# A change to a kernel

A Trainium2 kernel in Tile for eight cores. Each change is traced through the code before it is run; then its result is given, and at the end why.

## The inputs

From the reference program:

~~~python
kernel_name = 'mk_adaln_d1_jaxref_r8_40161d'
_drawn_inputs = setup_float32
def setup_float32(seed: int=0):
    np.random.seed(seed)
    _w = jnp.asarray
    def _L0_attn_setup():
        import jax, jax.numpy as jnp
        import numpy as np
        B, L, E, H = (4, 128, 128, 16)
        D = E // H
        SPARSITY = 0.4
        NEG_INF = jnp.float32(-1e+30)
        key = jax.random.key(0)
        ks = jax.random.split(key, 8)
        s = 0.02
        return {'hidden_states': jax.random.normal(ks[0], (B, L, E), jnp.float32), 'qkv_w': jax.random.normal(ks[1], (3 * E, E), jnp.float32) * s, 'qkv_b': jax.random.normal(ks[2], (3 * E,), jnp.float32) * s, 'r_w1': jax.random.normal(ks[3], (E // 4, E), jnp.float32) * s, 'r_b1': jax.random.normal(ks[4], (E // 4,), jnp.float32) * s, 'r_w2': jax.random.normal(ks[5], (H, E // 4), jnp.float32) * s, 'r_b2': jax.random.normal(ks[6], (H,), jnp.float32) * s}
    _L0_attn_in = _L0_attn_setup()
    def _L0_ffn_setup():
        import jax, jax.numpy as jnp
        import numpy as np
        B, T, D, E = (4, 128, 128, 8)
        HD = 4 * D
        key = jax.random.key(0)
        k1, k2, k3, k4 = jax.random.split(key, 4)
        std = 0.5 * D ** (-0.5)
        bound = 3.0 ** 0.5 * std
        x = jax.random.normal(k1, (B, T, D), dtype=jnp.float32)
        router_w = jax.random.normal(k2, (E, D), dtype=jnp.float32) * 0.02
        expert_fc = jax.random.uniform(k3, (E, D, HD), dtype=jnp.float32, minval=-bound, maxval=bound)
        expert_proj = jax.random.normal(k4, (E, D, HD), dtype=jnp.float32) * 0.02
        return {'x': x, 'router_w': router_w, 'expert_fc': expert_fc, 'expert_proj': expert_proj}
    _L0_ffn_in = _L0_ffn_setup()
    _L0_c = _w((lambda *s: np.random.randn(*s).astype(np.float32) * 0.05)(1, 128))
    _L0_wmod = _w((lambda *s: np.random.randn(*s).astype(np.float32) * 0.05)(128, 6 * 128) * 128 ** (-0.5))
    _d = {'L0_attn_hidden_states': _L0_attn_in['hidden_states'], 'L0_attn_qkv_w': _L0_attn_in['qkv_w'], 'L0_attn_qkv_b': _L0_attn_in['qkv_b'], 'L0_attn_r_w1': _L0_attn_in['r_w1'], 'L0_attn_r_b1': _L0_attn_in['r_b1'], 'L0_attn_r_w2': _L0_attn_in['r_w2'], 'L0_attn_r_b2': _L0_attn_in['r_b2'], 'L0_ffn_router_w': _L0_ffn_in['router_w'], 'L0_ffn_expert_fc': _L0_ffn_in['expert_fc'], 'L0_ffn_expert_proj': _L0_ffn_in['expert_proj'], 'L0_c': _L0_c, 'L0_wmod': _L0_wmod}
    _x0 = _d['L0_attn_hidden_states']
    _d['L0_attn_hidden_states'] = jax.random.normal(jax.random.fold_in(jax.random.key(0), 1), (1, 2048, 128), dtype=_x0.dtype)
    del _x0
    return _d
def setup_float32(seed=0):
    import zlib
    import numpy as np
    out = dict(_drawn_inputs(seed))
    spreads = {}
    factors = {'L0_attn_qkv_w': 8.0,
     'L0_attn_qkv_b': 8.0,
     'L0_attn_r_w1': 8.0,
     'L0_attn_r_b1': 8.0,
     'L0_attn_r_w2': 8.0}
    for name, (base, spread) in spreads.items():
        noise = np.random.default_rng([zlib.crc32(name.encode()), seed]).standard_normal(out[name].shape)
        drawn = base * np.exp(spread * noise) if base else spread * noise
        out[name] = jnp.asarray(drawn.astype(out[name].dtype))
    for name, factor in factors.items():
        out[name] = (out[name] * factor).astype(out[name].dtype)
    return out
def setup_inputs():
    return {k: jnp.asarray(v).astype(jnp.bfloat16) for k, v in setup_float32(0).items()}
~~~

## The kernel

This version passes the check below. Parts that the changes do not touch are left out, as marked.

~~~python
from concourse import bass, mybir
from concourse.kernels.custom_comms.mesh import (
    tile_mesh_allgather_device,
    tile_mesh_alltoall_device,
)
FP = mybir.dt.float32
BF = mybir.dt.bfloat16
I32 = mybir.dt.int32
U32 = mybir.dt.uint32
OP = mybir.AluOpType
AF = mybir.ActivationFunctionType
AX = mybir.AxisListType
GROUPS = [list(range(8))]
K_KEEP = 819
SL = 126
NCH = 13
LIM = 70.0
NBIG = 32
CEPS = 3.0 / (1 << 13)
UNIT = 33.0 / (1 << 22)
STEPS = [UNIT * 4096, UNIT * 64, UNIT]
N_DVE = [1024, 984, 860]
def input_shard_spec():
    c8 = ("core_a", "core_b", "hbm")
    return {"L0_attn_r_w2": (c8, None), "L0_attn_r_b2": (c8,)}
def kernel(tc, ins, outs):
    nc = tc.nc
    V, A, G, T, SP = nc.vector, nc.scalar, nc.gpsimd, nc.tensor, nc.sync
    x_d = ins["L0_attn_hidden_states"]
    out_d = outs[0]
    with tc.sbuf_pool(name="sb", bufs=1) as sb:
        def st(shape, dt, name):
            return sb.tile(shape, dt, name=name, tag=name)
        pidx = st([128, 1], FP, "pidx")
        G.iota(pidx[:], pattern=[[0, 1]], base=0, channel_multiplier=1, allow_small_or_imprecise_dtypes=True)
        col = st([128, 128], FP, "col")
        G.iota(col[:], pattern=[[1, 128]], base=0, channel_multiplier=0, allow_small_or_imprecise_dtypes=True)
        x_sb = st([128, 16, 128], BF, "x_sb")
        xv = x_d[0].rearrange("(p t) d -> p t d", t=16)
        ccol = st([128, 1], BF, "ccol")
        A.dma_start(out=ccol[:], in_=ins["L0_c"].rearrange("o d -> d o"))
        for i in range(4):
            (SP, A)[i % 2].dma_start(out=x_sb[:, 4 * i : 4 * i + 4, :], in_=xv[:, 4 * i : 4 * i + 4, :])
        wmod = st([128, 768], BF, "wmod")
        SP.dma_start(out=wmod[:], in_=ins["L0_wmod"][:, :])
        w1row = st([32, 128], BF, "w1row")
# ... lines 47 to 52 left out
        b2 = st([128, 2], BF, "b2")
        SP.dma_start(out=b2[:], in_=ins["L0_attn_r_b2"].rearrange("(o h) -> o h", o=1).broadcast_to([128, 2]))
        pid = G.partition_id()
        wrow = st([48, 128], BF, "wrow")
# ... lines 57 to 61 left out
        G.dma_start(out=brow[:].rearrange("o (b r) -> o b r", b=3), in_=qkvb[:, :, bass.ds(pid * 16, 16)])
        xmy = st([128, 2, 128], BF, "xmy")
        G.dma_start(out=xmy[:].unsqueeze(2), in_=x_d[0].rearrange("(p u r) d -> p u r d", u=2, r=8)[:, :, bass.ds(pid, 1), :])
        wga = st([128, 2, 9], BF, "wga")
        G.memset(wga[:], 0.0)
        G.dma_start(out=wga[:, :, 0:8], in_=ins["L0_wmod"][:, bass.ds(pid * 16 + 256, 16)].rearrange("p (h k) -> p h k", h=2))
# ... lines 68 to 70 left out
        ms.__enter__()
        ident = st([128, 128], BF, "ident")
        V.tensor_scalar(ident[:], col[:], pidx[:], None, op0=OP.is_equal)
        nident = st([128, 128], BF, "nident")
        le = st([128, 128], BF, "le")
        tri = st([128, 128], BF, "tri")
        V.tensor_scalar(tri[:], col[:], pidx[:], None, op0=OP.is_gt)
        V.tensor_scalar(le[:], col[:], pidx[:], None, op0=OP.is_le)
        V.tensor_scalar(nident[:], col[:], pidx[:], -1.0, op0=OP.is_equal, op1=OP.mult)
        mhalf = st([128, 1], FP, "mhalf")
# ... lines 81 to 100 left out
        pjT = st([128, 4, 8, 128], BF, "pjT")
        offs = st([128, 3], FP, "offs")
        def constants_a():
            G.tensor_copy(bq_rep[:, :, 0:16], brow[:, 0:16].unsqueeze(1).broadcast_to([1, 4, 16]))
            G.tensor_copy(bkv_row[:], brow[:, 16:48].rearrange("p (v h d) -> p h v d", v=2, h=2))
            for i in range(2):
                G.tensor_copy(w2pad[32 * i : 32 * i + 32, i, :], w2T[32 * i : 32 * i + 32, :])
            G.tensor_copy(w2rep[:], w2pad[:].unsqueeze(3).broadcast_to([64, 2, 2, 64]))
            G.tensor_scalar(b2h[:, 0:2], b2[:], 0.5, None, op0=OP.mult)
            G.tensor_copy(b2h[0:64, 2:3], b2h[0:64, 0:1])
            G.tensor_copy(b2h[64:128, 2:3], b2h[64:128, 1:2])
            G.memset(pjT[0:1, 0, 0, 0:1], 0.0)
            G.memset(fc_sb[0:1, 0, 0:1], 0.0)
        ones = st([128, 128], BF, "ones")
        blk = st([128, 3, 128], BF, "blk")
        kc = st([128, 3, 3], FP, "kc")
        two = st([128, 1], FP, "two")
        c64 = st([128, 1], BF, "c64")
        pos4 = st([128, 4, 2, 16], FP, "pos4")
# ... lines 120 to 122 left out
        hrow = st([1, 6, 16], BF, "hrow")
        kvr = st([128, 2, 17, 16], BF, "kvr")
        rmask = st([128, 6, 16], BF, "rmask")
        cidx = st([128, 2, 7, 16], BF, "cidx")
# ... lines 127 to 134 left out
        def constants_b():
            G.tensor_scalar(idx64[:], pidx[:], 64.0, -64.0, op0=OP.is_ge, op1=OP.mult)
            G.tensor_tensor(idx64[:], idx64[:], pidx[:], op=OP.add)
            base = -1.0
            for q in range(3):
                G.tensor_scalar(offs[:, q : q + 1], idx64[:], STEPS[q], base, op0=OP.mult, op1=OP.add)
                base -= STEPS[q]
            for q in range(3):
                G.memset(kc[:, q, :], 2.0 * K_KEEP - (2048.0 - N_DVE[q]))
            G.memset(kc[0:64, :, 1:2], 1.0e9)
            G.memset(kc[64:128, :, 0:1], 1.0e9)
            G.memset(two[:], 2.0)
            G.memset(c64[:], 64.0)
            G.memset(locr[:], -1.0)
# ... lines 149 to 151 left out
            G.memset(hrow[:, 1:6:2, :], 63.0)
            G.memset(kvr[:, :, 16:17, :], 4.0)
            G.memset(blk[:], 0.0)
            for q, w in enumerate((4096.0, 64.0, 1.0)):
# ... lines 156 to 171 left out
        qT2 = [st([128, 2048], BF, f"qT2{h}") for h in range(2)]
        s_key = st([128, 2048], FP, "s_key")
        s3 = st([128, 3, 2, 16], FP, "s3")
        mod = st([128, 4], FP, "mod")
        wall = st([128, 88], BF, "wall")
# ... lines 177 to 179 left out
        kTs = [st([128, (KT0[i + 1] - KT0[i]) * SL], BF, f"kT{i}") for i in range(4)]
        def kt_of(c, lo=0, hi=SL):
            i = max(q for q in range(4) if KT0[q] <= c)
            o = (c - KT0[i]) * SL
            return kTs[i][:, o + lo : o + hi]
        wkq = st([128, 48], BF, "wkq")
        psx = tc.psum_pool(name="psx", bufs=1)
        pxp = psx.__enter__()
        with tc.psum_pool(name="psf", bufs=1) as pf:
            def ps(shape, dt, name, tag, bufs=1):
                return pf.tile(shape, dt, name=name, tag=tag, bufs=2 if tag in ("a", "t") else 1)
            pd = pxp.tile([128, 512], FP, name="pd", tag="p")
            def warm(n, src):
                for _ in range(n):
                    T.matmul(pd[:, 0 : src.shape[-1]], lhsT=ident[:], rhs=src, start=True, stop=True)
            th = st([128, 1], FP, "th")
            A.activation(th[:], ccol[:], AF.Tanh, scale=0.5)
# ... lines 197 to 200 left out
            def bn(t):
                V.bn_stats(stats[t // 8][:, t % 8, :], x_sb[:, t, :])
            def chain(g):
                s_, d_, v_, m_ = stats[g], dif[g], var[g], mean[g]
                V.tensor_tensor(d_[:], s_[:, :, 1], s_[:, :, 4], op=OP.subtract)
                V.tensor_tensor(m_[:], s_[:, :, 1], s_[:, :, 4], op=OP.add)
                yield
                V.tensor_tensor(v_[:], s_[:, :, 2], s_[:, :, 5], op=OP.add)
                V.tensor_tensor(d_[:], d_[:], d_[:], op=OP.mult)
                yield
                V.tensor_scalar(m_[:], m_[:], 0.5, None, op0=OP.mult)
                V.tensor_scalar(d_[:], d_[:], 0.25, 1e-5, op0=OP.mult, op1=OP.add)
                yield
# ... lines 214 to 219 left out
            def norm(t, eng):
                g, i = t // 8, t % 8
                o = xn[t // 4][:, t % 4, :]
                if eng is A:
                    A.activation(o, x_sb[:, t, :], AF.Identity, bias=nmr[g][:, i : i + 1], scale=rstd[g][:, i : i + 1])
                else:
                    eng.tensor_scalar(o, x_sb[:, t, :], mean[g][:, i : i + 1], rstd[g][:, i : i + 1], op0=OP.subtract, op1=OP.mult)
            pw1 = ps([128, 88], BF, "pw1", "a")
            pm = ps([128, 8], FP, "pm", "a")
            pzt = pxp.tile([128, 227], FP, name="pzt", tag="x")
            pkv = ps([128, 2, 512], FP, "pkv", "kv")
            warm(10, x_sb[:, 0:4, :].rearrange("p a b -> p (a b)"))
            for t in range(8):
# ... lines 233 to 243 left out
            next(ch)
            V.tensor_tensor(schl[:, 1:2], sc[:], schl[:, 0:1], op=OP.subtract)
            for n, k in enumerate((0, 1, 3, 4)):
                for u in range(2):
# ... lines 248 to 252 left out
            def tr(j):
                pts[j] = ps([128, 512], BF, "pt", "t")
                for i in range(4):
                    T.transpose(pts[j][:, 128 * i : 128 * i + 128], xn[j][:, i, :], ident[:])
            def ht(j):
                cs = slice(512 * j, 512 * j + 512)
                V.tensor_scalar(hT[:, cs], pts[j][:], mod[:, 1:2], mod[:, 0:1], op0=OP.mult, op1=OP.add)
            def hid(j):
                cs = slice(512 * j, 512 * j + 512)
                g, i = j // 2, j % 2
                if i == 0:
                    phs[g] = ps([64, 512], FP, "ph", "a")
                T.matmul(phs[g][32 * i : 32 * i + 32, :], lhsT=wall[:, 0:32], rhs=hT[:, cs], start=True, stop=True)
            def relu(g):
                A.activation(h1[:, g, :], phs[g][:], AF.Relu, bias=b1[:])
            def kq(j):
                for t in range(4 * j, 4 * j + 4):
                    T.matmul(pkv[:, t // 8, 48 * (t % 8) : 48 * (t % 8) + 48], lhsT=hT[:, 128 * t : 128 * t + 128], rhs=wkq[:], start=True, stop=True)
            def key(j):
                cs = slice(512 * j, 512 * j + 512)
                pz = pxp.tile([128, 512], FP, name="pz", tag="p") if j == 0 else ps([128, 512], FP, "pz", "a" if j == 1 else "t")
                T.matmul(pz[:], lhsT=w2rep[:, j % 2].rearrange("p a b -> p (a b)"), rhs=h1[:, j // 2, :], start=True, stop=True)
                A.activation(s_key[:, cs], pz[:], AF.Tanh, scale=0.5, bias=b2h[:, 2:3])
            def ktok(g):
                for k in range(4):
                    o = pzt[:, 16 * g : 16 * g + 16].rearrange("p (i k h) -> p i k h", i=2, k=4)[:, :, k, :]
                    T.matmul(o, lhsT=h1[:, g, 128 * k : 128 * k + 128], rhs=w2pad[:], start=True, stop=True)
            def biases():
                T.matmul(pzt[:, 32:33], lhsT=bq_rep[:].rearrange("p a b -> p (a b)"), rhs=onerow[:, 0:1], start=True, stop=True)
                T.matmul(pzt[:, 33:65], lhsT=onerow[:], rhs=bkv_row[:].rearrange("p a b c -> p (a b c)"), start=True, stop=True)
                T.matmul(pzt[:, 65:81], lhsT=onerow[:], rhs=brow[:, 0:16], start=True, stop=True)
                for u in range(2):
                    T.matmul(pzt[:, 81:99], lhsT=scb[:, u, :], rhs=wga[:].rearrange("p a b -> p (a b)"), start=u == 0, stop=u == 1)
                for u in range(2):
                    T.matmul(pzt[:, 99:227], lhsT=scb[:, u, :], rhs=wmod[:, 640:768], start=u == 0, stop=u == 1)
            def kvev(g):
                pv = pkv[:, g, 0:384].rearrange("p (t c) -> p t c", c=48)
                V.tensor_tensor(
                    kvr[:, :, 0:16, 8 * g : 8 * g + 8],
                    pv[:, :, 0:32].rearrange("p t (h c) -> p h c t", h=2),
                    bias[:, 1:33].rearrange("p (h c) -> p h c", h=2).unsqueeze(3).broadcast_to([128, 2, 16, 8]),
                    op=OP.add,
                )
                V.tensor_tensor(qtk[:, 8 * g : 8 * g + 8, :], pv[:, :, 32:48], bias[:, 33:49].unsqueeze(1).broadcast_to([128, 8, 16]), op=OP.add)
            norm(0, V)
            norm(1, A)
            norm(2, V)
            norm(3, A)
            tr(0)
            warm(1, x_sb[:, 0:4, :].rearrange("p a b -> p (a b)"))
            T.transpose(pw1[:, 0:32], w1row[:], ident[0:32, 0:32])
            T.transpose(pw1[:, 32:80], wrow[:], ident[0:48, 0:48])
            T.transpose(pw1[:, 80:88], rwrow[:], ident[0:8, 0:8])
            constants_a()
            SP.dma_start(out=zq[:].rearrange("p (k t) a b -> p k (t a b)", k=8), in_=zeros[:].unsqueeze(1).broadcast_to([128, 8, 256]))
            SP.dma_start(out=kbuf[:].rearrange("p c a b -> p (c a b)").rearrange("p (k f) -> p k f", k=8), in_=zeros[0:SL, 0:208].unsqueeze(1).broadcast_to([SL, 8, 208]))
            SP.dma_start(out=fc_sb[:], in_=ins["L0_ffn_expert_fc"].rearrange("e d h -> d e h"))
            SP.dma_start_transpose(out=pjT[:].rearrange("p j e d -> p j (e d)"), in_=ins["L0_ffn_expert_proj"].rearrange("e d h -> (e d) h"))
            G.tensor_copy(scb[:], schl[:].unsqueeze(2).broadcast_to([128, 2, 128]))
            for t in range(13, 16):
                bn(t)
            ch = chain(1)
            next(ch)
            V.tensor_tensor(mod[:], pm[:, 0:4], madd[:], op=OP.add)
            next(ch)
            norm(4, A)
            next(ch)
            norm(5, A)
# ... lines 321 to 336 left out
            warm(1, x_sb[:, 0:4, :].rearrange("p a b -> p (a b)"))
            norm(8, V)
            norm(10, V)
            ht(1)
            tr(2)
            hid(1)
            warm(2, x_sb[:, 0:4, :].rearrange("p a b -> p (a b)"))
            norm(12, V)
            norm(13, V)
            norm(14, V)
            norm(15, V)
            ht(2)
            tr(3)
            relu(0)
            hid(2)
            key(0)
            ht(3)
            hid(3)
            V.tensor_copy(bias[:], pzt[:, 32:227])
            relu(1)
            key(1)
            kq(0)
            kq(1)
            kvev(0)
            key(2)
            key(3)
            kq(2)
            kq(3)
            ktok(0)
            ktok(1)
            constants_b()
            graw = bias[:, 49:195]
            gsg = st([128, 146], FP, "gsg")
            gng = st([128, 146], FP, "gng")
            G.tensor_scalar(gsg[:], graw, 0.0, 2.0, op0=OP.is_ge, op1=OP.mult)
            G.tensor_scalar(gsg[:], gsg[:], -1.0, None, op0=OP.add)
            G.tensor_tensor(gng[:], graw, gsg[:], op=OP.mult)
            G.tensor_copy(wq_rep[:, :, 0:16], wall[:, 32:48].unsqueeze(1).broadcast_to([128, 4, 16]))
            sq = [st([128, 16, 2, 8], BF, "sqq"), st([128, 2, 8, 16], BF, "sqk")]
            s4 = [st([128, 16, 2, 4], FP, "sq4"), st([128, 2, 4, 16], FP, "sk4")]
            s2 = [st([128, 16, 2, 2], FP, "sq2"), st([128, 2, 2, 16], FP, "sk2")]
            qn = st([128, 16, 2], FP, "qn")
            kn = st([128, 2, 16], FP, "kn")
            def squares():
                for g in range(2):
                    ts = slice(8 * g, 8 * g + 8)
                    G.tensor_tensor(sq[0][:, ts].rearrange("p t h d -> p t (h d)"), qtk[:, ts], qtk[:, ts], op=OP.mult)
                G.tensor_tensor(s4[0][:], sq[0][:, :, :, 0:4], sq[0][:, :, :, 4:8], op=OP.add)
                G.tensor_tensor(s2[0][:], s4[0][:, :, :, 0:2], s4[0][:, :, :, 2:4], op=OP.add)
                G.tensor_tensor(qn[:], s2[0][:, :, :, 0], s2[0][:, :, :, 1], op=OP.add)
                G.tensor_tensor(sq[1][:], kvr[:, :, 0:8, :], kvr[:, :, 0:8, :], op=OP.mult)
                G.tensor_tensor(s4[1][:], sq[1][:, :, 0:4, :], sq[1][:, :, 4:8, :], op=OP.add)
                G.tensor_tensor(s2[1][:], s4[1][:, :, 0:2, :], s4[1][:, :, 2:4, :], op=OP.add)
                G.tensor_tensor(kn[:], s2[1][:, :, 0, :], s2[1][:, :, 1, :], op=OP.add)
            qm = st([128, 2], BF, "qm")
            qx = st([2, 1], FP, "qx")
            qd = st([2, 2], BF, "qd")
            qmax = st([128, 2], FP, "qmax")
            nbig = st([128, 2, 16], BF, "nbig")
            pqm = ps([2, 128], BF, "pqm", "t")
            pqb = ps([128, 2], FP, "pqb", "t")
            def queries_mm():
                pq = ps([128, 2, 512], FP, "pq", "kv")
                for k in range(2):
                    c0 = 1024 * len(pqs) + 512 * k
                    T.matmul(pq[:, k, :], lhsT=wq_rep[:].rearrange("p a b -> p (a b)"), rhs=hT[:, c0 : c0 + 512], start=True, stop=True)
                pqs.append(pq)
            def queries_ev(g):
                A.activation(qT[:, 1024 * g : 1024 * g + 1024], pqs[g][:].rearrange("p a b -> p (a b)"), AF.Identity, bias=bias[:, 0:1])
            pqs = []
            def warmx(n, w=512):
                for _ in range(n):
                    T.matmul(pd[:, 0:w], lhsT=ident[:], rhs=hT[:, 0:w], start=True, stop=True)
            accs = [ps([128, 1], FP, f"acc{q}", "a") for q in range(2)]
            pd = pxp.tile([128, 512], FP, name="pd", tag="p")
            accB = pxp.tile([128, 3, 2], FP, name="accB", tag="x")
            thr = offs[:, 0:1]
            for q in range(3):
                jv = st([128, N_DVE[q]], BF, f"jv{q}")
                ja = st([128, 2048 - N_DVE[q]], BF, f"ja{q}")
                cv = st([128, 1], FP, f"cv{q}")
                ca = st([128, 1], FP, f"ca{q}")
                V.scalar_tensor_tensor(jv[:], s_key[:, 0 : N_DVE[q]], thr, two[:].broadcast_to([128, N_DVE[q]]), op0=OP.is_ge, op1=OP.mult, accum_out=cv[:])
                A.activation(ja[:], s_key[:, N_DVE[q] : 2048], AF.Sign, bias=thr, scale=-1.0, accum_out=ca[:])
                if q == 0:
                    warmx(6)
                    kvev(1)
                    squares()
                    for h in range(2):
                        A.activation(s3[:, 1, h, :], pzt[:, h:32:2], AF.Tanh, scale=0.5, bias=b2h[:, h : h + 1])
                    G.tensor_copy(s3[:, 2], s3[:, 1])
                elif q == 1:
                    V.tensor_reduce(qm[:], qn[:].rearrange("p t h -> p h t"), axis=AX.X, op=OP.max)
                    T.transpose(pqm[:], qm[:], ident[:])
                else:
                    warmx(3)
                    T.matmul(pqb[:], lhsT=ones[0:2, :], rhs=qd[:], start=True, stop=True)
                    warmx(2)
                    V.tensor_tensor(kn[:], kn[:], pqb[:].unsqueeze(2).broadcast_to([128, 2, 16]), op=OP.mult)
                    V.tensor_scalar(nbig[:], kn[:], 8.0 * LIM * LIM, -4.0, op0=OP.is_le, op1=OP.mult)
                mk = st([128, 3], BF, f"mk{q}")
                V.tensor_scalar(mk[:], kc[:, q, :], ca[:], cv[:], op0=OP.add, op1=OP.is_le)
                if q < 2:
                    T.matmul(accs[q][:], lhsT=blk[:, q, :], rhs=mk[:, 2:3], start=q == 0, stop=True)
                if q == 0:
                    T.matmul(accs[1][:], lhsT=blk[:, q, :], rhs=mk[:, 2:3], start=True, stop=False)
                    T.matmul(accB[:].rearrange("p k h -> p (k h)"), lhsT=onerow[:], rhs=locr[:, 0, :], start=True, stop=False)
                    for k in range(3):
                        T.matmul(accB[:].rearrange("p k h -> p (k h)"), lhsT=stepw[0:1, k, :], rhs=locr[:, k // 2, :], start=False, stop=False)
                T.matmul(accB[:], lhsT=stepw[:, q, :], rhs=mk[:, 0:2].unsqueeze(1).broadcast_to([128, 3, 2]), start=False, stop=q == 2)
                if q == 1:
                    V.tensor_reduce(qx[:], pqm[:], axis=AX.X, op=OP.max)
                    G.tensor_scalar(gng[:], gng[:], 0.25, None, op0=OP.max)
                    G.tensor_scalar(qd[:], ident[0:2, 0:2], qx[:], None, op0=OP.mult)
                    G.tensor_tensor(gate[:], gsg[:], gng[:], op=OP.mult)
                    G.iota(iota_s[:], pattern=[[1, SL], [0, 4]], base=-62, channel_multiplier=0, allow_small_or_imprecise_dtypes=True)
                elif q == 2:
                    V.tensor_tensor(s3[:, 0], nbig[:], s3[:, 1], op=OP.add)
                if q < 2:
                    nthr = st([128, 1], FP, f"thr{q}")
                    V.scalar_tensor_tensor(nthr[:], accs[q][:], UNIT, offs[:, q + 1 : q + 2], op0=OP.mult, op1=OP.add)
                    thr = nthr[:]
                if q == 0:
                    queries_mm()
                    warmx(2)
            warmx(1)
            queries_ev(0)
            V.tensor_tensor(raw[:, 1:4], s3[:], accB[:].unsqueeze(3).broadcast_to([128, 3, 2, 16]), op=OP.is_ge)
            inc = st([128, 6, 16], BF, "inc")
            V.tensor_tensor_scan(
                inc[:].rearrange("p a t -> p (a t)"),
                rmask[:].rearrange("p a t -> p (a t)"),
                raw[:, 1:4].rearrange("p k h t -> p (k h t)"),
                0.0, op0=OP.mult, op1=OP.add,
            )
            pp = ps([128, 6, 16], FP, "pp", "a")
            T.matmul(pp[:], lhsT=onerow[:], rhs=hrow[:], start=True, stop=False)
            warmx(1)
            T.matmul(pp[:], lhsT=tri[:], rhs=inc[:, :, 15:16].broadcast_to([128, 6, 16]), start=False, stop=False)
            T.matmul(pp[:], lhsT=ident[:], rhs=inc[:], start=False, stop=False)
            T.matmul(pp[:, 2:6, :], lhsT=le[:], rhs=inc[:, 0:4, 15:16].broadcast_to([128, 4, 16]), start=False, stop=False)
            T.matmul(pp[:, 2:6, :], lhsT=nident[:], rhs=inc[:, 0:4, :], start=False, stop=True)
            warmx(1)
            warmx(1, 256)
            m = st([128, 3, 2, 16], BF, "m")
            V.tensor_tensor(m[:], raw[:, 1:4], raw[:, 0:3], op=OP.subtract)
            tb = st([128, 2, 16], BF, "tb")
            G.tensor_scalar(tb[:], nbig[:], 0.25, 1.0, op0=OP.mult, op1=OP.add)
            G.tensor_tensor(tb[:], tb[:], m[:, 2], op=OP.mult)
            pf2 = ps([1, 34], FP, "pf2", "a")
# ... lines 487 to 489 left out
            pos = st([128, 2, 16], FP, "pos")
            V.tensor_reduce(pos[:], pos4[:].rearrange("p k h t -> p h t k"), axis=AX.X, op=OP.add)
            fl = st([1, 1], FP, "fl")
            V.tensor_reduce(fl[:], pf2[:], axis=AX.X, op=OP.max)
            chb = st([128, 2, 16], BF, "chb")
            V.tensor_scalar(chb[:], pos[:], (1.0 + CEPS) / SL, -192.0 * CEPS, op0=OP.mult, op1=OP.add)
            V.tensor_scalar(flag[:], fl[:], float(NBIG) + 0.5, None, op0=OP.is_gt)
            slot = st([128, 2, 16], BF, "slot")
            V.scalar_tensor_tensor(slot[:], chb[:], -float(SL), pos[:], op0=OP.mult, op1=OP.add)
# ... lines 499 to 506 left out
            S = [st([128, 3 + h, SL, 4], BF, f"S{h}") for h in range(2)]
            SA = st([128, 2, 4, SL], BF, "SA")
            X = [st([128, 4, 119, 4], BF, f"X{h}") for h in range(2)]
            def onehot(h, g, n):
                V.tensor_tensor(
                    S[h][:, g : g + n],
                    iota_s[:].unsqueeze(1).broadcast_to([128, n, SL, 4]),
                    slot[:, h, 4 * g : 4 * g + 4 * n].rearrange("p (g r) -> p g r", r=4).unsqueeze(2).broadcast_to([128, n, SL, 4]),
                    op=OP.is_equal,
                )
            d2 = [st([128, 4, SL], BF, f"d2{i}") for i in range(2)]
            def onehot_a(i):
                for k in range(4):
                    A.activation(d2[i][:, k, :], iota_s[:, :, 0], AF.Square, bias=slotf[:, i, 12 - 4 * i + k : 13 - 4 * i + k], scale=-1.0)
                A.activation(SA[:, i], d2[i][:], AF.Relu, bias=onef[:], scale=-1.0)
            def onehot_x(h, g, eng):
                eng.tensor_tensor(
                    X[h][:, g].rearrange("p (c k) r -> p c k r", c=7),
                    kvr[:, h, :, 4 * g : 4 * g + 4].unsqueeze(1).broadcast_to([128, 7, 17, 4]),
                    oh[:, h, :, 4 * g : 4 * g + 4].unsqueeze(2).broadcast_to([128, 7, 17, 4]),
                    op=OP.mult,
                )
            def compact(h, g):
                last = (2, 3)[h]
                for t in range(4 * g, 4 * g + 4):
                    one = SA[:, h, t % 4, :] if (h, g) in ((0, 3), (1, 2)) else S[h][:, g, :, t % 4]
                    T.matmul(pxv[h][:].rearrange("p a b -> p (a b)"), lhsT=one, rhs=X[h][:, g, :, t % 4], start=t == 0, stop=t == 4 * last + 3)
            def fill_k(h, k0=0, n=7, rows=SL):
                cs = slice(6 * h + k0, 6 * h + k0 + n)
                px = pxv[h][0:rows, k0 : k0 + n]
                V.tensor_scalar(kbuf[0:rows, cs, :, 8 * h : 8 * h + 8], px[:, :, 0:8].unsqueeze(2).broadcast_to([rows, n, 4, 8]), 0.25 / 8.0**0.5, None, op0=OP.mult)
                V.tensor_scalar(kbuf[0:rows, cs, :, 16 + h], px[:, :, 16:17].broadcast_to([rows, n, 4]), -0.0625, None, op0=OP.mult)
            def fill_v(h, k0=0, n=7, rows=SL):
                cs = slice(6 * h + k0, 6 * h + k0 + n)
                V.tensor_tensor(
                    vbuf[0:rows, cs, 9 * h : 9 * h + 9], pxv[h][0:rows, k0 : k0 + n, 8:17],
                    gate[0:rows, 9 * h : 9 * h + 9].unsqueeze(1).broadcast_to([rows, n, 9]), op=OP.mult,
                )
            def kt(i):
                c0, n = KT0[i], KT0[i + 1] - KT0[i]
                pk = ps([128, 4, SL], FP, "pk", "a")
                for k in range(n):
                    T.matmul(pk[:, k, :], lhsT=kbuf[:, c0 + k].rearrange("p a b -> p (a b)"), rhs=ident[0:SL, 0:SL], start=True, stop=True)
                A.copy(kTs[i][:], pk[:, 0:n, :].rearrange("p a b -> p (a b)"))
            def kt_b(i):
                c0, n = KT0[i], KT0[i + 1] - KT0[i]
                pk = pxp.tile([128, 4, SL], FP, name="pkb", tag="x")
                for k in range(n):
                    T.matmul(pk[:, k, :], lhsT=kbuf[:, c0 + k].rearrange("p a b -> p (a b)"), rhs=ident[0:SL, 0:SL], start=True, stop=True)
                V.tensor_copy(kTs[i][:], pk[:, 0:n, :].rearrange("p a b -> p (a b)"))
            def true_max():
                with tc.If(rv > 0):
# ... lines 559 to 561 left out
                    pxv[1] = pxp.tile([SL, 7, 17], FP, name="px1b", tag="x")
# ... lines 563 to 570 left out
                    for t in range(16):
                        part = sb.tile([128, 4], FP, name="part", tag="part", bufs=2)
                        for k, ps_ in enumerate(((kTs[0][:],), (kTs[1][:], kTs[2][:, 0:63]), (kTs[2][:, 63 : 4 * SL],), (kTs[3][:],))):
                            pmx = pxp.tile([128, 512], FP, name="pmx", tag="x")
                            o = 0
                            for p in ps_:
                                T.matmul(pmx[:, o : o + p.shape[-1]], lhsT=qT[:, 128 * t : 128 * t + 128], rhs=p, start=True, stop=True)
                                o += p.shape[-1]
                            V.tensor_reduce(part[:, k : k + 1], pmx[:, 0:o], axis=AX.X, op=OP.max)
                        V.tensor_reduce(mfb[:, t, :], part[:].rearrange("p (h k) -> p h k", h=2), axis=AX.X, op=OP.max)
            def shift_a(h, j, n=1, pm1=None):
                if pm1 is None:
                    pm1 = pxp.tile([128, 4 * n, NBIG], FP, name="pm1", tag="x")
                for i in range(4 * n):
                    t = 4 * j + i
                    T.matmul(pm1[:, i], lhsT=qT[:, 128 * t : 128 * t + 128], rhs=kt_of(6, 63, 63 + NBIG) if h else kbig[:], start=True, stop=True)
                mxt = sb.tile([128, 4 * n], FP, name="mxt", tag=f"mxt{n}", bufs=2)
                V.tensor_reduce(mxt[:], pm1[:], axis=AX.X, op=OP.max)
                ts = slice(4 * j, 4 * (j + n))
                def finish():
                    V.tensor_tensor(
                        zq[:, ts, :, 16 + h],
                        mxt[:].unsqueeze(2).broadcast_to([128, 4 * n, 4]),
                        mfb[:, ts, h : h + 1].broadcast_to([128, 4 * n, 4]),
                        op=OP.max,
                    )
                return finish
            def shift_b(h, j, n=1):
                pq2 = pxp.tile([128, 4 * n, 128], BF, name="pq2", tag="x")
                cs = slice(512 * j, 512 * (j + n))
                for i in range(4 * n):
                    T.transpose(pq2[:, i], zq[:, 4 * j + i].rearrange("p a b -> p (a b)"), ident[:])
                V.tensor_tensor(qT2[h][:, cs], pq2[:].rearrange("p a b -> p (a b)"), qT[:, cs], op=OP.add)
            pxv = [pxp.tile([SL, 7, 17], FP, name="px0", tag="p"), ps([SL, 7, 17], FP, "px1", "t")]
            kbig = st([128, NBIG], BF, "kbig")
            onehot(0, 0, 2)
            V.tensor_tensor(oh[:], cidx[:], chb[:].unsqueeze(2).broadcast_to([128, 2, 7, 16]), op=OP.is_equal)
            onehot_x(0, 3, G)
            onehot_x(0, 0, V)
# ... lines 610 to 627 left out
            pkb = pxp.tile([128, NBIG], FP, name="pkb", tag="x")
            T.matmul(pkb[:], lhsT=kbuf[:, 0].rearrange("p a b -> p (a b)"), rhs=ident[0:SL, 0:NBIG], start=True, stop=True)
            V.tensor_copy(kbig[:], pkb[:])
            wd2 = ps([128, 512], FP, "wd2", "a")
            T.matmul(wd2[:], lhsT=ident[:], rhs=hT[:, 0:512], start=True, stop=True)
            onehot(1, 3, 1)
            fa = shift_a(0, 0)
# ... lines 635 to 663 left out
        def residual(u):
            V.tensor_tensor(x2[u][:], rcv[u][:].rearrange("p r k -> p (r k)"), xmy[:, u, :], op=OP.add)
            V.bn_stats(st2[u][:], x2[u][:])
            V.bn_aggr(mv2[u][:], st2[u][:])
            if u == 0:
                G.tensor_scalar(rs2[u][:], mv2[u][:, 1:2], 1e-5, None, op0=OP.add)
                G.tensor_tensor(rs2[u][:], rs2[u][:], mhalf[:], op=OP.pow)
            else:
                A.activation(rs2[u][:], mv2[u][:, 1:2], AF.Sqrt, bias=epst[:])
                V.reciprocal(rs2[u][:], rs2[u][:])
        def scale2(u):
            V.tensor_scalar(xn2[u][:], x2[u][:], mv2[u][:, 0:1], rs2[u][:], op0=OP.subtract, op1=OP.mult)
        def norm2(u):
            ph2 = pxp.tile([128, 128], BF, name="ph2", tag="x")
            T.transpose(ph2[:], xn2[u][:], ident[:])
            V.tensor_scalar(h2T[u][:], ph2[:], mod[:, 3:4], mod[:, 2:3], op0=OP.mult, op1=OP.add)
        def route_a(u):
            plg = pxp.tile([128, 8], FP, name="plg", tag="x")
            T.matmul(plg[:], lhsT=h2T[u][:], rhs=wall[:, 80:88], start=True, stop=True)
            V.max(mx[u][:], plg[:])
            V.max_index(mi[u][:], mx[u][:], plg[:])
            V.tensor_copy(mif[u][:], mi[u][:, 0:1])
            G.tensor_copy(mff[u][:], mi[u][:, 0:1])
            G.tensor_scalar(mask[u][:], iota8[:], mff[u][:], None, op0=OP.is_equal)
        def route_b(u):
            idxb[u] = pxp.tile([128, 128], FP, name="idxb", tag="x")
            T.matmul(idxb[u][:], lhsT=mif[u][:].broadcast_to([128, 128]), rhs=ident[:], start=True, stop=True)
            for e in range(8):
                V.scalar_tensor_tensor(h2m[u][:, e, :], idxb[u][:], float(e), h2T[u][:], op0=OP.is_equal, op1=OP.mult)
        def fc(u, k, e0, e1, js=None):
            for e in range(e0, e1):
                for j in js or (2 * k, 2 * k + 1):
                    T.matmul(pfc[u, k][:, j % 2, :], lhsT=fc_sb[:, e, 128 * j : 128 * j + 128], rhs=h2m[u][:, e, :], start=e == 0 and j % 2 == 0, stop=e == 7 and j % 2 == 1)
        with tc.psum_pool(name="psa", bufs=1, reuse_waits="tile") as pa:
# ... lines 698 to 700 left out
            bw = st([128, 8], FP, "bw")
            G.tensor_scalar(wcf[:], wall[:, 80:88], mod[:, 3:4], None, op0=OP.mult)
            G.tensor_copy(wc[:, 0], wcf[:])
            G.tensor_tensor(wc[:, 1], wcf[:], wc[:, 0], op=OP.subtract)
            G.tensor_copy(sh[:, 0:1], mod[:, 2:3])
            G.tensor_tensor(sh[:, 1:2], mod[:, 2:3], sh[:, 0:1], op=OP.subtract)
            def shift_logits():
                pbw = pxp.tile([128, 8], FP, name="pbw", tag="x")
                for i in range(2):
                    T.matmul(pbw[:], lhsT=sh[:, i : i + 1].broadcast_to([128, 128]), rhs=wall[:, 80:88], start=i == 0, stop=i == 1)
                V.tensor_copy(bw[:], pbw[:])
            for j in range(4):
                for e in (0, 4):
                    o = pjT[:, j, e : e + 4, :]
                    G.tensor_tensor(o, o, gb.unsqueeze(1).broadcast_to([128, 4, 128]), op=OP.mult)
            def scores(g, mid=()):
                full = pa.tile([128, 3, 512], FP, name="pst", tag="s", bufs=2)
                if len(g) == 1:
                    pfc[0, 1] = full[:, 1, 0:256].rearrange("p (a b) -> p a b", a=2)
                pT = sb.tile([SL, 3, 512], BF, name="pT", tag="pT", bufs=4)
                n = len(g)
                k0 = 1 if g[0] == (0, 0) else 0
                for k, (j, c) in enumerate(g):
                    if k == 2:
# ... lines 725 to 727 left out
                    if k < k0:
                        o = pxp.tile([SL, 512], FP, name="pst0", tag="p")[:]
                    T.matmul(o, lhsT=kt_of(c), rhs=qT2[c // 6 if c < 12 else 1][:, 512 * j : 512 * j + 512], start=True, stop=True)
                    if k < k0:
                        A.activation(pT[:, k, :], o, AF.Exp)
                A.activation(pT[:, k0:n, :], full[0:SL, k0:n, :], AF.Exp)
                return pT
            oA = st([128, 16, 18], BF, "oA")
            def value(j, c, pT, k):
# ... lines 737 to 743 left out
                if c == 12:
                    pv = po[:, js, :].rearrange("p t (h k) -> p t h k", h=2)
                    rd = sb.tile([128, 4, 2], FP, name="rd", tag="rd", bufs=2)
# ... lines 747 to 763 left out
            def start(gi):
                pT = scores(groups[gi], mids.get(gi, ()))
                todo.append([(j, c, pT, k) for k, (j, c) in enumerate(groups[gi])])
            left = []
            def values():
                left.extend(todo.pop(0))
                while left:
                    j, c, pT, k = left.pop(0)
                    value(j, c, pT, k)
                    if c in (5, 12) and todo:
                        break
# ... lines 775 to 778 left out
            po = pxp.tile([128, 16, 18], FP, name="po", tag="p")
# ... lines 780 to 805 left out
            full2 = pa.tile([128, 3, 512], FP, name="full2", tag="s", bufs=2)
# ... lines 807 to 817 left out
        with tc.psum_pool(name="pse", bufs=1, reuse_waits="tile") as pe:
            def ps2(shape, dt, name, tag, bufs):
                return pe.tile(shape, dt, name=name, tag=tag, bufs=bufs)
# ... lines 821 to 823 left out
            def square(u, k, eng):
                pv = pfc[u, k][:, :, :]
                if eng is A:
                    A.activation(rel[u][k][:], pv, AF.Relu)
                    A.activation(act[u][k][:], rel[u][k][:], AF.Square)
                else:
                    V.tensor_scalar(rel[u][k][:], pv, 0.0, None, op0=OP.max)
                    V.tensor_tensor(act[u][k][:], rel[u][k][:], rel[u][k][:], op=OP.mult)
            def proj(u, q, js=range(4)):
                if (u, q) not in py:
                    py[u, q] = ps2([128, 2, 128], FP, "py", "c", 4)
                for j in js:
                    T.matmul(py[u, q][:], lhsT=act[u][j // 2][:, j % 2, :], rhs=pjT[:, j, 2 * q : 2 * q + 2, :], start=j == 0, stop=j == 3)
            def pick(u, q, eng):
                if eng is V:
                    V.tensor_tensor(ysb[u][q][:], py[u, q][:], mask[u][:, 2 * q : 2 * q + 2].unsqueeze(2).broadcast_to([128, 2, 128]), op=OP.mult)
                else:
                    for i in range(2):
                        A.activation(ysb[u][q][:, i, :], py[u, q][:, i, :], AF.Copy, scale=mask[u][:, 2 * q + i : 2 * q + i + 1])
            pz = {}
            def rows(u, es):
                for e in es:
                    if e == 0:
                        pz[u] = pxp.tile([128, 128], FP, name="pz", tag="p")
                    T.matmul(pz[u][:], lhsT=ident[:], rhs=ysb[u][e // 2][:, e % 2, :], start=e == 0, stop=e == es[-1])
            def share(u):
                tile_mesh_allgather_device(tc, every[u][:], res[u][:], "R p f -> S p R f", replica_groups=GROUPS, stream=2 + u)
                SP.dma_start(out=outv[:, u, :], in_=every[u][:].rearrange("p r f -> p (r f)"))
# ... lines 852 to 865 left out
            pyc = pxp.tile([128, 128], BF, name="pyc", tag="x")
# ... lines 867 to 871 left out
            plg = pxp.tile([128, 8], FP, name="plg", tag="x")
# ... lines 873 to 875 left out
            ph2 = pxp.tile([128, 128], BF, name="ph2b", tag="p")
# ... lines 877 to 913 left out
            pl = [ps2([128, 128], FP, "pl0", "c", 4), pxp.tile([128, 128], FP, name="pl1", tag="x")]
# ... lines 915 to 931 left out
~~~

## The check

Each version is built for the chip and then run in the instruction-level simulator with its race detector on. The run must end, and the outputs must be finite and agree with the reference within bounds. A version can fail by a data race, a semaphore race, a deadlock, NaN or inf, wrong values, a read of memory that it has not written, or a refusal by the build. The simulator fills memory that was never written with NaN and refuses most reads of bytes that still belong to an earlier tile. Tile gives a tile its slot at its first write; tiles of one tag take their slots in the order in which the code first writes them, while other ready work may be reordered; a deadlock over slots is found when the kernel is built.

## Change 1, to the kernel above

~~~diff
--- before.py
+++ after.py
@@ -19,7 +19,7 @@
 CEPS = 3.0 / (1 << 13)
 UNIT = 33.0 / (1 << 22)
 STEPS = [UNIT * 4096, UNIT * 64, UNIT]
-N_DVE = [1024, 984, 860]
+N_DVE = [1344, 984, 860]
 def input_shard_spec():
     c8 = ("core_a", "core_b", "hbm")
     return {"L0_attn_r_w2": (c8, None), "L0_attn_r_b2": (c8,)}
@@ -293,6 +293,8 @@
                     bias[:, 1:33].rearrange("p (h c) -> p h c", h=2).unsqueeze(3).broadcast_to([128, 2, 16, 8]),
                     op=OP.add,
                 )
+            def qtev(g):
+                pv = pkv[:, g, 0:384].rearrange("p (t c) -> p t c", c=48)
                 V.tensor_tensor(qtk[:, 8 * g : 8 * g + 8, :], pv[:, :, 32:48], bias[:, 33:49].unsqueeze(1).broadcast_to([128, 8, 16]), op=OP.add)
             norm(0, V)
             norm(1, A)
@@ -358,6 +360,7 @@
             kq(0)
             kq(1)
             kvev(0)
+            qtev(0)
             key(2)
             key(3)
             kq(2)
@@ -377,17 +380,21 @@
             s2 = [st([128, 16, 2, 2], FP, "sq2"), st([128, 2, 2, 16], FP, "sk2")]
             qn = st([128, 16, 2], FP, "qn")
             kn = st([128, 2, 16], FP, "kn")
-            def squares():
+            def squares(i):
+                if i == 1:
+                    G.tensor_tensor(sq[1][:], kvr[:, :, 0:8, :], kvr[:, :, 0:8, :], op=OP.mult)
+                    G.tensor_tensor(s4[1][:], sq[1][:, :, 0:4, :], sq[1][:, :, 4:8, :], op=OP.add)
+                    G.tensor_tensor(s2[1][:], s4[1][:, :, 0:2, :], s4[1][:, :, 2:4, :], op=OP.add)
+                    G.tensor_tensor(kn[:], s2[1][:, :, 0, :], s2[1][:, :, 1, :], op=OP.add)
+                    return
                 for g in range(2):
                     ts = slice(8 * g, 8 * g + 8)
+                    if g == 1:
+                        G.tensor_scalar(gng[:], gng[:], 0.25, None, op0=OP.max)
                     G.tensor_tensor(sq[0][:, ts].rearrange("p t h d -> p t (h d)"), qtk[:, ts], qtk[:, ts], op=OP.mult)
                 G.tensor_tensor(s4[0][:], sq[0][:, :, :, 0:4], sq[0][:, :, :, 4:8], op=OP.add)
                 G.tensor_tensor(s2[0][:], s4[0][:, :, :, 0:2], s4[0][:, :, :, 2:4], op=OP.add)
                 G.tensor_tensor(qn[:], s2[0][:, :, :, 0], s2[0][:, :, :, 1], op=OP.add)
-                G.tensor_tensor(sq[1][:], kvr[:, :, 0:8, :], kvr[:, :, 0:8, :], op=OP.mult)
-                G.tensor_tensor(s4[1][:], sq[1][:, :, 0:4, :], sq[1][:, :, 4:8, :], op=OP.add)
-                G.tensor_tensor(s2[1][:], s4[1][:, :, 0:2, :], s4[1][:, :, 2:4, :], op=OP.add)
-                G.tensor_tensor(kn[:], s2[1][:, :, 0, :], s2[1][:, :, 1, :], op=OP.add)
             qm = st([128, 2], BF, "qm")
             qx = st([2, 1], FP, "qx")
             qd = st([2, 2], BF, "qd")
@@ -416,26 +423,29 @@
                 ja = st([128, 2048 - N_DVE[q]], BF, f"ja{q}")
                 cv = st([128, 1], FP, f"cv{q}")
                 ca = st([128, 1], FP, f"ca{q}")
-                V.scalar_tensor_tensor(jv[:], s_key[:, 0 : N_DVE[q]], thr, two[:].broadcast_to([128, N_DVE[q]]), op0=OP.is_ge, op1=OP.mult, accum_out=cv[:])
+                kcq = kc[:, q, :]
+                lo = 0
+                if q == 0:
+                    lo = 1024
+                    cv0 = st([128, 1], FP, "cv0")
+                    kcq = st([128, 3], FP, "kcq")[:]
+                    V.scalar_tensor_tensor(jv[:, 0:lo], s_key[:, 0:lo], thr, two[:].broadcast_to([128, lo]), op0=OP.is_ge, op1=OP.mult, accum_out=cv0[:])
+                V.scalar_tensor_tensor(jv[:, lo:], s_key[:, lo : N_DVE[q]], thr, two[:].broadcast_to([128, N_DVE[q] - lo]), op0=OP.is_ge, op1=OP.mult, accum_out=cv[:])
+                if q == 0:
+                    V.tensor_scalar(kcq, kc[:, 0, :], cv0[:], None, op0=OP.subtract)
+                    qtev(1)
                 A.activation(ja[:], s_key[:, N_DVE[q] : 2048], AF.Sign, bias=thr, scale=-1.0, accum_out=ca[:])
                 if q == 0:
                     warmx(6)
-                    kvev(1)
-                    squares()
+                    squares(0)
                     for h in range(2):
                         A.activation(s3[:, 1, h, :], pzt[:, h:32:2], AF.Tanh, scale=0.5, bias=b2h[:, h : h + 1])
-                    G.tensor_copy(s3[:, 2], s3[:, 1])
-                elif q == 1:
-                    V.tensor_reduce(qm[:], qn[:].rearrange("p t h -> p h t"), axis=AX.X, op=OP.max)
-                    T.transpose(pqm[:], qm[:], ident[:])
-                else:
+                elif q == 2:
                     warmx(3)
                     T.matmul(pqb[:], lhsT=ones[0:2, :], rhs=qd[:], start=True, stop=True)
                     warmx(2)
-                    V.tensor_tensor(kn[:], kn[:], pqb[:].unsqueeze(2).broadcast_to([128, 2, 16]), op=OP.mult)
-                    V.tensor_scalar(nbig[:], kn[:], 8.0 * LIM * LIM, -4.0, op0=OP.is_le, op1=OP.mult)
                 mk = st([128, 3], BF, f"mk{q}")
-                V.tensor_scalar(mk[:], kc[:, q, :], ca[:], cv[:], op0=OP.add, op1=OP.is_le)
+                V.tensor_scalar(mk[:], kcq, ca[:], cv[:], op0=OP.add, op1=OP.is_le)
                 if q < 2:
                     T.matmul(accs[q][:], lhsT=blk[:, q, :], rhs=mk[:, 2:3], start=q == 0, stop=True)
                 if q == 0:
@@ -444,18 +454,26 @@
                     for k in range(3):
                         T.matmul(accB[:].rearrange("p k h -> p (k h)"), lhsT=stepw[0:1, k, :], rhs=locr[:, k // 2, :], start=False, stop=False)
                 T.matmul(accB[:], lhsT=stepw[:, q, :], rhs=mk[:, 0:2].unsqueeze(1).broadcast_to([128, 3, 2]), start=False, stop=q == 2)
+                if q == 0:
+                    kvev(1)
+                    squares(1)
+                    G.tensor_copy(s3[:, 2], s3[:, 1])
+                elif q == 1:
+                    V.tensor_reduce(qm[:], qn[:].rearrange("p t h -> p h t"), axis=AX.X, op=OP.max)
+                    T.transpose(pqm[:], qm[:], ident[:])
+                if q < 2:
+                    nthr = st([128, 1], FP, f"thr{q}")
+                    V.scalar_tensor_tensor(nthr[:], accs[q][:], UNIT, offs[:, q + 1 : q + 2], op0=OP.mult, op1=OP.add)
+                    thr = nthr[:]
                 if q == 1:
                     V.tensor_reduce(qx[:], pqm[:], axis=AX.X, op=OP.max)
-                    G.tensor_scalar(gng[:], gng[:], 0.25, None, op0=OP.max)
                     G.tensor_scalar(qd[:], ident[0:2, 0:2], qx[:], None, op0=OP.mult)
                     G.tensor_tensor(gate[:], gsg[:], gng[:], op=OP.mult)
                     G.iota(iota_s[:], pattern=[[1, SL], [0, 4]], base=-62, channel_multiplier=0, allow_small_or_imprecise_dtypes=True)
                 elif q == 2:
+                    V.tensor_tensor(kn[:], kn[:], pqb[:].unsqueeze(2).broadcast_to([128, 2, 16]), op=OP.mult)
+                    V.tensor_scalar(nbig[:], kn[:], 8.0 * LIM * LIM, -4.0, op0=OP.is_le, op1=OP.mult)
                     V.tensor_tensor(s3[:, 0], nbig[:], s3[:, 1], op=OP.add)
-                if q < 2:
-                    nthr = st([128, 1], FP, f"thr{q}")
-                    V.scalar_tensor_tensor(nthr[:], accs[q][:], UNIT, offs[:, q + 1 : q + 2], op0=OP.mult, op1=OP.add)
-                    thr = nthr[:]
                 if q == 0:
                     queries_mm()
                     warmx(2)
~~~

### Trace

1. Hunks in order.
 - `N_DVE[0]` goes from 1024 to 1344. This resizes `jv0` and `ja0` and changes `kc[:, 0, :]`.
 - `kvev` is split: `kvev(g)` writes `kvr`, and the new `qtev(g)` writes `qtk`. Both read `pkv` (tag "kv") and `bias`.
 - `qtev(0)` follows `kvev(0)`.
 - `squares(i)` is split, and the `gng` max moves into it.
 - The q = 0 count is done in two pieces, with new tiles `cv0` and `kcq`. `qtev(1)` is placed there.
 - `squares(0)` stays early. `kvev(1)`, `squares(1)` and the `s3[:, 2]` copy move after the accB matmul.
 - The `qm` reduce and `pqm` transpose move after the accB matmul of q = 1.
 - `nthr` moves before the `qx` reduce.
 - The `kn` and `nbig` work moves after the accB matmul of q = 2.

2. Arithmetic of the count at q = 0. `constants_b` sets `kc` to `2.0 * K_KEEP - (2048.0 - N_DVE[q])`, which is 1638 - 704 = 934 (it was 614). ACT covers 704 keys, and its Sign sum is 704 - 2·(keys above), ties aside. The test becomes 934 - cv0 + ca <= cv, which reduces to 1638 <= 2·(keys at or above) over all 2048. The 1e9 entries minus at most 2048 stay far above any `cv`, so those columns still give 0. The total agrees.

3. Slices of the count. At q = 0 the pieces are `s_key[:, 0:1024]` and `s_key[:, 1024:1344]`, with outputs `jv[:, 0:1024]` and `jv[:, 1024:]` (320 columns), and a `two` broadcast of 1024 and 320. ACT reads 1344:2048 into a 704-column `ja`. At q = 1 and q = 2, `lo` is 0 and `kcq` is `kc[:, q, :]`, as before. Columns 1024:1344 come from `key(2)`, issued well before. Shapes match and no key is counted twice or missed.

4. New operands. `V.tensor_scalar(kcq, kc[:, 0, :], cv0[:], None, op0=OP.subtract)` has an fp32 [128,3] tensor and a [128,1] pointer scalar, all in SBUF at partition 0. Two SBUF tensor inputs in different quadrants, the hang that the Trainium skill describes under "VectorE: DVE Perf Modes", do not arise here. The accumulator result is consumed by the next Vector work. That same page says program order alone leaves such a statistic stale, but these are tracked tiles, so the dependency receives its semaphore.

5. Names of the new tiles. `cv = st([128, 1], FP, f"cv{q}")` at q = 0 has the name and tag "cv0". The added `cv0 = st([128, 1], FP, "cv0")` has the same tag, and `sb` has `bufs=1`. Two different tiles thus share one slot. Do the two sums land in the same bytes, or does the slot never come free?

6. The slot by hand. The slot goes to the tile at its first write, not at `st`. The first Vector count writes variable `cv0`, so that tile holds the slot first, although `cv` was created earlier. The second count writes `cv` and must wait until `cv0` is released. The only reader of `cv0` is the `kcq` subtract, which stands after the second count in the code. If Vector instructions had to stay in code order, this would be a cycle. Likely, by the check's text: Only first writes within one tag are held to that order, however; other ready work may move. The subtract needs `kc` (GpSimd, `constants_b`), `cv0`, and the fresh tile `kcq`. It needs nothing from `cv` or from the second count.

7. The resulting order is first count, subtract, release, second count, mk0. While the second count lacks a slot, the subtract is ready and can be scheduled ahead of it. The second count then overwrites bytes whose last reader precedes it, and mk0 reads `cv` with the first part already folded into `kcq`. The tiles do not overlap in time, so neither value is lost. `cv` frees after mk0, and no later tile uses that tag (`cv1`, `cv2` differ). This costs a fixed order but closes no cycle, provided the scheduler passes over the blocked count, as the stated scheduling allows.

8. `pkv` and tag "kv". Its readers are `kvev(0)`, `qtev(0)`, `qtev(1)` and `kvev(1)`. The next "kv" tile is `pq`, first written in `queries_mm()` at the end of q = 0, after `kvev(1)` in the code. `kvev(1)` waits on no `pq` value, so the release comes. `qtev(1)` reads columns 32:48 of each 48 in bank 1, written by `kq(2)` and `kq(3)`; `bias` was copied earlier.

9. `pzt` and `accB`, tag "x". `accB` is first written at q = 0. The readers of `pzt` are the `bias` copy and the two Tanh activations, all before it in the code. The moved `kvev(1)` uses `bias` and `pkv`, not `pzt`, so no late reader of `pzt` appears.

10. GpSimd chain. `squares(0)` reads all of `qtk`, for g = 0 and g = 1, and both `qtev` calls precede it. Between the two multiplies it runs the `gng` max once; `gng` was written before by `G.tensor_tensor(gng[:], graw, gsg[:], ...)`, and `gate` is formed later, at q = 1. The old max was deleted, and repeating it would not have changed the value. `squares(1)` reads `kvr` rows 0:8 after `kvev(1)` and fills `kn`, whose next user is q = 2. `s3[:, 2]` is copied after the Tanh writes and read after the loop. Every producer still precedes its consumer.

11. Tag "t" and the moved reductions. `pqm` is first written at q = 1 by the transpose, after `qm`, and `qx` reads it later in the same trip. `pqb` is first written at q = 2 and read by the moved `kn` multiply, then `nbig`, then `s3[:, 0]`. With two buffers the order pqm, pqb, px1 is unchanged, and the PE never waits on a reader that needs a later PE result.

12. Cross-engine cycle test. At q = 0, V's `kvev(1)` comes after mk0, which waits on ACT's Sign. ACT's Sign and Tanh wait on nothing from `squares`. G's `squares(1)` waits on V, and the PE's `pq` waits on V. At q = 1, `qm` waits on `qn` from G, the transpose on `qm`, `nthr` on `accs[1]`, `qx` on `pqm`, and `qd` on `qx`. All edges run forward. `accs` tiles in tag "a" keep their first-write order, with `start` and `stop` unchanged.

13. Space. `jv0` grows by 640 bytes and `ja0` shrinks by 640. `kcq` adds one small slot, and `cv0` shares one. Growth is negligible. Any use of `N_DVE` in left-out lines cannot be seen.

14. Weighing. Arithmetic, producers and PSUM slots hold. The riskiest access is the write of `cv` into the one-slot tag "cv0" while `cv0` still has a reader later in the code. It is closed by the `kcq` subtract depending only on `cv0` and `kc`, so it can run first. The forecast is a pass; the alternative is a slot deadlock at build, should the subtract not be allowed ahead of the second count.

Verdict before the run: it passes the check (chance of passing: 70 in 100).

### Result

The version deadlocked.

~~~text
concourse.bass_interp.DeadlockException: Deadlock detected!
Tile cv0_484 (needed by I-489, InstTensorScalarPtr from kernel.py::433) is waiting for a slot of tag 'cv0' (without tag= or offset=, a tile's tag is its name) of pool 'sb' (bufs=1); all of that tag's slots are held by cv0_486.
If the tiles on a line above must be live at the same time, raise bufs= for their tag or give some of them another tag.
Core 0, ins I-490, InstTensorScalarPtr from kernel.py::435 deadlocked waiting for instruction I-489, InstTensorScalarPtr from kernel.py::433 to start in instruction I-490
Core 0, ins I-491, InstTensorTensor from kernel.py::298 deadlocked waiting for instruction I-490, InstTensorScalarPtr from kernel.py::435 to start in instruction I-491
Core 0, ins I-501, InstTensorTensor from kernel.py::394 deadlocked waiting for instruction I-491, InstTensorTensor from kernel.py::298 to complete in instruction I-501
Core 0, ins I-502, InstTensorTensor from kernel.py::395 deadlocked waiting for instruction I-501, InstTensorTensor from kernel.py::394 to complete in instruction I-502
Core 0, ins I-503, InstTensorTensor from kernel.py::396 deadlocked waiting for instruction I-502, InstTensorTensor from kernel.py::395 to complete in instruction I-503
Core 0, ins I-504, InstTensorTensor from kernel.py::397 deadlocked waiting for instruction I-503, InstTensorTensor from kernel.py::396 to complete in instruction I-504
Core 0, ins I-508, InstTensorScalarPtr from kernel.py::448 deadlocked waiting for instruction I-490, InstTensorScalarPtr from kernel.py::435 to complete in instruction I-508
Core 0, ins I-508, InstTensorScalarPtr from kernel.py::448 deadlocked waiting for instruction I-489, InstTensorScalarPtr from kernel.py::433 to complete in instruction I-508
Core 0, ins I-508, InstTensorScalarPtr from kernel.py::448 deadlocked waiting for instruction I-491, InstTensorTensor from kernel.py::298 to start in instruction I-508
Core 0, ins I-509, InstMatmult from kernels/ti
~~~

## Trying a fix

Steps 5 to 7 found the shared tag 'cv0' of pool 'sb'. cv0_486 holds its only slot, cv0_484 waits for it in I-489 (the second count), and I-490, the `kcq` subtract that frees it, waits for I-489 to start. The three partial sums need separate tags; the message is cut at its end.

~~~diff
--- before.py
+++ after.py
@@ -428,5 +428,5 @@
                 if q == 0:
                     lo = 1024
-                    cv0 = st([128, 1], FP, "cv0")
+                    cv0 = st([128, 1], FP, "cvlo")
                     kcq = st([128, 3], FP, "kcq")[:]
                     V.scalar_tensor_tensor(jv[:, 0:lo], s_key[:, 0:lo], thr, two[:].broadcast_to([128, lo]), op0=OP.is_ge, op1=OP.mult, accum_out=cv0[:])
~~~

With tag "cvlo" the first count has a slot of its own, so I-489 can start at once and I-490 follows it in code order. Both sums are live together, as `kcq` and mk0 need. The new tile adds one small slot to 'sb'. The remaining risk is a second fault behind the first: the moved `kvev(1)`, `pqm` and `qd` work, or the tags "kv" and "t". Steps 8 to 12 find those orders forward, so a pass is likely. Chance of passing: 88 in 100.

The patched version passed the check.

The pass confirms that a separate tag removes the slot wait, and no second fault showed in the check; the patched version was not run on a chip. The patch cures the fault for the check and gives up one small slot. "The three partial sums need separate tags" is false: only two shared 'cv0', and with the `kcq` subtract between the counts those two could share it. Nor do `kcq` and mk0 "need" both sums live together. That placement was not run.

## Why change 1 failed

The deciding rules are the one-slot tag, from `tag=name` and `bufs=1` in the code, and the Vector order, from the message: the subtract was not issued ahead of the second count, although it takes no data from it. Before the change each trip made one `cv` tile, and the f-string gave the three trips the distinct tags `cv0`, `cv1` and `cv2`, so no two of these tiles met in one slot.

On a chip. The build stops while the instructions are being ordered, so no program exists and nothing reaches a chip.

The trace in hindsight. Step 5 found the shared tag and step 6 came to the cycle, then dismissed it: "Only first writes within one tag are held to that order, however; other ready work may move." Permission to reorder was taken as ground to expect that the scheduler would pull the subtract past a Vector instruction stalled on a slot. Nothing printed says that it must, and the message shows that it did not.

The printed order was enough to raise the alarm: the second `V.scalar_tensor_tensor` stands before the only reader of variable `cv0`, on the same engine, with `bufs=1`.

Step 7 then built a schedule on that assumption; its order "first count, subtract, release, second count" did not arise, and its "closes no cycle" is false. Step 12's "All edges run forward" left out the `cv0` slot edge. Step 4's "consumed by the next Vector work" is also wrong for the first count: the second count stands between it and the subtract. Step 14 named the deadlock as the alternative but ranked it below the pass; its "so it can run first" infers an issue order from data dependencies alone. The arithmetic of step 2 recounts correctly: 1638 - 704 = 934.

To carry over. When a change adds a tile through a helper that uses the name as the tag, expand every f-string name for each trip and look for a match in a one-slot pool. If two tiles match and share one slot, no reader of the first may have to wait for the second one's first write, for example through data or, where the engine keeps the order of the code, through its place behind that write on the same engine. Either put the first one's last reader before that write in the code, or raise `bufs=` for their tag, or give the tiles separate tags; do not count on the scheduler to move that reader ahead on the same engine.
